# A change to a kernel

A Trainium2 kernel in Tile for eight cores. Each change is traced through the code before it is run; then its result is given, and at the end why.

## The inputs

From the reference program:

~~~python
kernel_name = 'mk_conv_preact_d2_conv_nchw32_r4_3a4aba'
~~~

The reference program's inputs, by name, type and shape, before any split over the cores:

~~~text
x: bfloat16 [8, 32, 128, 128]
L0_conv_weight: bfloat16 [32, 32, 3, 3]
L0_conv_bias: bfloat16 [32]
L1_conv_weight1: bfloat16 [32, 32, 36]
L1_conv_weight2: bfloat16 [32, 32, 36]
~~~

## The kernel

This version passes the check below.

~~~python
from contextlib import ExitStack
import numpy as np
from concourse import mybir
import concourse.bass as bass
from concourse.libnrt import PhysicalAddress, get_dma_mask_from_physical, logical_to_physical_core_id
A = mybir.AluOpType
AF = mybir.ActivationFunctionType
X = mybir.AxisListType.X
BF = mybir.dt.bfloat16
F32 = mybir.dt.float32
F16 = mybir.dt.float16
EPS = 1e-5
TAPS = [
    ((1, 1), [(0, 1.0)]),
    ((1, 2), [(15, 0.0317460335791111), (22, 0.9682539701461792)]),
    ((1, 0), [(18, 0.01587301678955555), (19, 0.01587301678955555), (25, 0.4841269850730896), (26, 0.4841269850730896)]),
    ((2, 1), [(16, 0.007936508394777775), (17, 0.02380952425301075), (23, 0.2420634925365448), (24, 0.726190447807312)]),
    ((0, 1), [(20, 0.02380952425301075), (21, 0.007936508394777775), (27, 0.726190447807312), (28, 0.2420634925365448)]),
]
def input_shard_spec():
    return {}
def _consts():
    k = np.arange(128)
    mg1 = (k[:, None] // 2 == k[None] // 2) / 16.0
    mg2 = ((k[:, None] % 32) // 2 == (k[None] % 32) // 2) / (64.0 * 512)
    mi2 = (k[:, None] % 32 == k[None] % 32) / (32.0 * 512)
    return np.concatenate([mg1, mg2, mi2], 1).astype(np.float32)
def kernel(tc, ins, outs):
    nc = tc.nc
    x, w0, b0, w1, w2 = (ins[k] for k in ("x", "L0_conv_weight", "L0_conv_bias", "L1_conv_weight1", "L1_conv_weight2"))
    o = outs[0]
    V, S, G, PE = nc.vector, nc.scalar, nc.gpsimd, nc.tensor
    ET = mybir.EngineType
    cn = nc.inline_tensor(_consts())
    with ExitStack() as es:
        sb = es.enter_context(tc.sbuf_pool(name="sb", bufs=1))
        tp = es.enter_context(tc.sbuf_pool(name="tp", bufs=1))
        t4 = es.enter_context(tc.sbuf_pool(name="t4", bufs=4))
        px = es.enter_context(tc.tile_pool(name="px", bufs=4, space=bass.MemoryType.PSUM))
        py = es.enter_context(tc.tile_pool(name="py", bufs=4, space=bass.MemoryType.PSUM))
        def T(shape, dt, name):
            return sb.tile(shape, dt, name=name)
        def bank(pool=None):
            return (pool or px).tile([128, 512], F32, name="px" if pool in (None, px) else "py")
        pid = nc.sync.partition_id()
        prev = (pid + 7) % 8
        nxt = (pid + 1) % 8
        es.enter_context(tc.manual_schedule(engines={ET.PE, ET.DVE, ET.Activation, ET.Pool, ET.SP}))
        al1 = T([128, 8, 2, 4], F32, "al1")
        alg = [T([128, 8, 4, 2], F32, f"alg{s}") for s in range(2)]
        ali = [T([128, 8, 4, 6], F32, f"ali{s}") for s in range(2)]
        alj = [T([128, 8, 4, 2], F32, f"alj{s}") for s in range(2)]
        rb = [T([128, 8, 4, 512], BF, f"rb{s}") for s in range(2)]
        ob = [T([128, 4, 512], BF, f"ob{s}") for s in range(2)]
        bufs = [al1[:]] + [t[:] for l in (alg, ali, alj, rb) for t in l]
        cc = es.enter_context(tc.collective(replica_groups=[list(range(8))], shared_outs=bufs, sems=35))
        sem = list(cc.sems)
        wn0 = T([32, 32, 9], BF, "wn0")
        wn = T([64, 32, 36], BF, "wn")
        bn = T([32, 1], BF, "bn")
        cst = T([128, 384], F32, "cst")
        S.dma_start(out=wn0[:], in_=w0.rearrange("o i a b -> o i (a b)"))
        S.dma_start(out=bn[:], in_=b0.rearrange("(o u) -> o u", u=1))
        S.dma_start(out=cst[:], in_=cn[:, :])
        mg1, mg2, mi2 = (cst[:, 128 * i:128 * i + 128] for i in range(3))
        xq = [T([128, 22, 128], BF, f"xq{s}") for s in range(2)]
        xr = [T([128, 4, 4, 128], BF, f"xr{s}") for s in range(2)]
        xvs = [x[4 * s:4 * s + 4].rearrange("b c h w -> (b c) h w") for s in range(2)]
        xps = [x[4 * s:4 * s + 4].rearrange("b c h w -> c b h w") for s in range(2)]
        for s in range(2):
            nc.sync.dma_start(out=xq[s][:, 3:19, :], in_=xvs[s][:, bass.ds(pid * 16, 16), :])
        for s in range(2):
            nc.sync.dma_start(out=xq[s][:, 0:3, :], in_=xvs[s][:, bass.ds(prev * 16 + 13, 3), :])
            nc.sync.dma_start(out=xq[s][:, 19:22, :], in_=xvs[s][:, bass.ds(nxt * 16, 3), :])
            if s == 0:
                nc.sync.dma_start(out=wn[0:32], in_=w1[:, :, :])
                nc.sync.dma_start(out=wn[32:64], in_=w2[:, :, :])
        for s in range(2):
            for q in range(4):
                nc.sync.dma_start(out=xr[s][32 * q:32 * q + 32], in_=xps[s][:, :, bass.ds(pid * 16 + 4 * q, 4), :])
        epsb = T([128, 1], F32, "epsb")
        G.memset(epsb[:], EPS)
        warm = T([128, 1], F32, "warm")
        S.activation(warm[:], epsb[:], AF.Abs_reciprocal_sqrt)
        ones = T([128, 128], F32, "ones")
        G.memset(ones[:], 1.0)
        ident = T([128, 128], F32, "ident")
        G.affine_select(out=ident[:], in_=ones[:], pattern=[[-1, 128]], base=0, channel_multiplier=1, compare_op=A.is_equal, fill=0.0)
        idb = T([128, 128], BF, "idb")
        G.tensor_copy(idb[:], ident[:])
        idh = T([32, 32], F16, "idh")
        G.tensor_copy(idh[:], ident[0:32, 0:32])
        sel = T([32, 4, 32], F32, "sel")
        G.tensor_copy(sel[:], ident[0:32, 0:32].unsqueeze(1).to_broadcast([32, 4, 32]))
        c1536 = T([128, 1], F32, "c1536")
        G.memset(c1536[:], 1536.0)
        zero = T([128, 64], F32, "zero")
        G.memset(zero[:], 0.0)
        Q = [T([128, 22, 130], F16, f"q{s}") for s in range(2)]
        Y = [T([128, 4, 8, 130], BF, f"y{s}") for s in range(2)]
        C1 = [T([128, 18, 130], BF, f"c1_{s}") for s in range(2)]
        RL = [T([128, 18, 130], BF, f"rl{s}") for s in range(2)]
        C2 = [T([128, 4, 512], BF, f"c2_{s}") for s in range(2)]
        for s in range(2):
            G.memset(Q[s][:, :, 0:130:129], 1536.0)
            G.memset(RL[s][:, :, 0:130:129], 0.0)
            G.memset(Y[s][:, :, 2:6, 0:130:129], 0.0)
        sw1 = T([32, 1], F32, "sw1")
        V.tensor_reduce(out=sw1[:], in_=wn0[:].rearrange("p a b -> p (a b)"), axis=X, op=A.max, apply_absolute_value=True)
        dsw = T([32, 32], F32, "dsw")
        V.tensor_scalar(out=dsw[:], in0=ident[0:32, 0:32], scalar1=sw1[:], scalar2=None, op0=A.mult)
        psw = bank()
        PE.matmul(psw[:, 0:32], ones[0:32, :], dsw[:], start=True, stop=True)
        swb = T([128, 1], F32, "swb")
        V.reduce_max(out=swb[:], in_=psw[:, 0:32], axis=X)
        isw = T([128, 1], F32, "isw")
        V.reciprocal(out=isw[:], in_=swb[:])
        MAG = 12582912.0
        qf = T([32, 9, 32], F32, "qf")
        qn = T([32, 10, 32], F16, "qn")
        V.tensor_scalar(out=isw[:], in0=isw[:], scalar1=127.0, scalar2=None, op0=A.mult)
        V.tensor_scalar(out=qf[:], in0=wn0[:].rearrange("p i t -> p t i"), scalar1=isw[0:32, :], scalar2=MAG, op0=A.mult, op1=A.add)
        V.tensor_scalar(out=qf[:], in0=qf[:], scalar1=-MAG, scalar2=127.0, op0=A.add, op1=A.min)
        V.tensor_scalar(out=qn[:, 0:9, :], in0=qf[:], scalar1=-127.0, scalar2=None, op0=A.max)
        qs = T([32, 32], F32, "qs")
        V.tensor_reduce(out=qs[:], in_=qn[:, 0:9, :].rearrange("p t i -> p i t"), axis=X, op=A.add)
        V.tensor_scalar(out=qn[:, 9, :], in0=qs[:], scalar1=-1.0, scalar2=None, op0=A.mult)
        off = T([128, 512], F16, "off")
        G.memset(off[:], 1536.0)
        bnf = T([32, 1], F32, "bnf")
        G.tensor_copy(bnf[:], bn[:])
        pbq = bank()
        PE.matmul(pbq[:, 0:1], sel[:].rearrange("p g c -> p (g c)"), bnf[:], start=True, stop=True)
        bcor = T([128, 1], F32, "bcor")
        S.activation(bcor[:], pbq[:, 0:1], AF.Identity)
        pid_g = nc.gpsimd.partition_id()
        mtab = T([128, 2, 8], F32, "mtab")
        G.memset(mtab[:], 1.0)
        G.memset(mtab[:, 0, 0:1], 0.0)
        G.memset(mtab[:, 1, 7:8], 0.0)
        mk = T([128, 2], F32, "mk")
        G.tensor_copy(mk[:], mtab[:, :, bass.ds(pid_g, 1)].rearrange("p a u -> p (a u)"))
        cmk = T([128, 2], F32, "cmk")
        G.tensor_scalar(out=cmk[:], in0=mk[:], scalar1=-1.0, scalar2=1.0, op0=A.mult, op1=A.add)
        bch = T([128, 2], F32, "bch")
        G.tensor_scalar(out=bch[:], in0=mk[:], scalar1=bcor[:], scalar2=0.0, op0=A.mult, op1=A.add)
        cmq = T([128, 2], F32, "cmq")
        G.tensor_scalar(out=cmq[:], in0=cmk[:], scalar1=1536.0, scalar2=None, op0=A.mult)
        st1 = T([128, 2, 4], F32, "st1")
        own = [xq[s][:, 3:19, :].rearrange("p h w -> p (h w)") for s in range(2)]
        for s in range(2):
            for k, op in ((2, A.max), (3, A.min)):
                jm = tp.tile([128, 2048], BF, name="jm")
                V.tensor_scalar(out=jm[:], in0=own[s], scalar1=1.0, scalar2=None, op0=A.mult, op1=op, accum_out=st1[:, s, k:k + 1])
        V.tensor_scalar(out=st1[:, :, 3], in0=st1[:, :, 3], scalar1=-1.0, scalar2=None, op0=A.mult)
        WL0 = T([128, 9, 32], F16, "WL0")
        WL9 = T([128, 4, 32], F16, "WL9")
        WL = [T([128, 5, 32], BF, f"WLd{i}") for i in range(2)]
        junk = T([128, 512], BF, "junk")
        G.memset(junk[:], 0.0)
        def warmup(p, n):
            for _ in range(n):
                PE.matmul(p[:], junk[:, 0:128], junk[:], start=True, stop=True)
        def spread(dst, src, row, e, taps, rep=None):
            p0 = bank()
            for t in range(taps + (rep is not None)):
                for g in range(4):
                    PE.matmul(p0[32 * g:32 * g + 32, 32 * t:32 * t + 32], src[row:row + 32, t, :], e, start=True, stop=True)
            S.activation(dst[:].rearrange("p t o -> p (t o)"), p0[:, 0:32 * taps], AF.Identity)
            if rep is not None:
                S.activation(rep[:], p0[:, 32 * taps:32 * taps + 32].unsqueeze(1).to_broadcast([128, 4, 32]), AF.Identity)
        pf = bank()
        for s in range(2):
            for j in range(16):
                PE.matmul(pf[:, 128 * s:128 * s + 128], own[s][:, 128 * j:128 * j + 128], idb[:], start=j == 0, stop=j == 15)
            jk = tp.tile([128, 2048], BF, name="jk")
            S.activation(jk[:], own[s], AF.Square, scale=float(1.0 / np.sqrt(2048.0)), accum_out=st1[:, s, 1:2])
        fs = T([128, 256], F32, "fs")
        S.activation(fs[:], pf[:, 0:256], AF.Identity, scale=1.0 / 2048)
        pm1 = bank()
        for s in range(2):
            PE.matmul(pm1[:, s:s + 1], fs[:, 128 * s:128 * s + 128], ones[:, 0:1], start=True, stop=True)
        S.activation(st1[:, :, 0], pm1[:, 0:2], AF.Identity)
        spread(WL0, qn, 0, idh[:], 9, WL9)
        def exch(al, st, k):
            cc.remote_dma_broadcast_einops(al, st, remote_sem=sem[k], repeat="R p f -> S p R f")
            cc.wait_inc(sem[k], 16, acquire=[al])
        def fl(ap):
            return ap.rearrange("p r a b -> p r (a b)")
        exch(fl(al1[:]), st1[:].rearrange("p s k -> p (s k)"), 0)
        xe = [T([128, 2, 2, 128], BF, f"xe{s}") for s in range(2)]
        ye = [T([128, 2, 2, 128], BF, f"ye{s}") for s in range(2)]
        def xbias(s):
            for i in range(4):
                v = xr[s][:, i]
                G.tensor_scalar(out=v, in0=v, scalar1=1.0, scalar2=bcor[:], op0=A.mult, op1=A.add)
        def xbias_edge(s):
            for e, j in ((0, 1), (1, 19)):
                G.tensor_scalar(out=xe[s][:, e], in0=xq[s][:, j:j + 2, :], scalar1=mk[:, e:e + 1], scalar2=bch[:, e:e + 1], op0=A.mult, op1=A.add)
        xbias(0)
        xbias_edge(0)
        acc = T([64, 5, 32], F32, "acc")
        kn = T([64, 5, 32], BF, "kn")
        for n in range(4):
            for t, (_, terms) in enumerate(TAPS):
                if n < len(terms):
                    k, c = terms[n]
                    dst = kn[:, t, :] if n == len(terms) - 1 else acc[:, t, :]
                    if n == 0:
                        V.tensor_scalar(out=dst, in0=wn[:, :, k], scalar1=c, scalar2=None, op0=A.mult)
                    else:
                        V.scalar_tensor_tensor(out=dst, in0=wn[:, :, k], scalar=c, in1=acc[:, t, :], op0=A.mult, op1=A.add)
        def moments(pref, mat, al, pool=None):
            n, k = al.shape[2], al.shape[3]
            pg = bank(pool)
            PE.matmul(pg[:, 0:8 * n * k], mat, al.rearrange("p r s k -> p (r s k)"), start=True, stop=True)
            mm = T([128, n, 2], F32, pref + "mm")
            V.tensor_reduce(out=mm[:], in_=pg[:, 0:8 * n * k].rearrange("p (r s k) -> p s k r", r=8, s=n)[:, :, 0:2, :], axis=X, op=A.add)
            nv = T([128, n], F32, pref + "nv")
            V.tensor_tensor(out=nv[:], in0=mm[:, :, 0], in1=mm[:, :, 0], op=A.mult)
            V.tensor_tensor(out=nv[:], in0=mm[:, :, 1], in1=nv[:], op=A.subtract)
            sd = T([128, n], F32, pref + "sd")
            S.activation(sd[:], nv[:], AF.Abs_reciprocal_sqrt, bias=epsb[:])
            return mm, sd
        def recip(pref, sd, n):
            return sd
        mx = T([128, 2, 2], F32, "mx")
        V.tensor_reduce(out=mx[:], in_=al1[:, :, :, 2:4].rearrange("p r s k -> p s k r"), axis=X, op=A.max)
        pw = bank(py)
        mm1, sd1 = moments("g1", mg1, al1[:])
        for i in range(2):
            spread(WL[i], kn, 32 * i, idb[32 * i:32 * i + 32, 32 * i:32 * i + 32], 5)
        warmup(pw, 4)
        mean = mm1[:, :, 0]
        va = T([128, 2], F32, "va")
        vb = T([128, 2], F32, "vb")
        nm = T([128, 2], F32, "nm")
        V.tensor_tensor(out=va[:], in0=mx[:, :, 0], in1=mean, op=A.subtract)
        V.tensor_tensor(out=vb[:], in0=mx[:, :, 1], in1=mean, op=A.add)
        V.tensor_scalar(out=nm[:], in0=mean, scalar1=-1.0, scalar2=None, op0=A.mult)
        V.tensor_tensor(out=va[:], in0=va[:], in1=vb[:], op=A.max)
        r1 = recip("g1", sd1, 2)
        vm = T([128, 1], F32, "vm")
        V.tensor_tensor(out=va[:], in0=va[:], in1=r1[:], op=A.mult)
        V.tensor_tensor(out=vm[:], in0=va[:, 0:1], in1=va[:, 1:2], op=A.max)
        dg = T([128, 128], F32, "dg")
        V.tensor_scalar(out=dg[:], in0=ident[:], scalar1=vm[:], scalar2=None, op0=A.mult)
        pd = bank()
        PE.matmul(pd[:, 0:128], ones[:], dg[:], start=True, stop=True)
        warmup(pw, 3)
        sx = T([128, 1], F32, "sx")
        V.reduce_max(out=sx[:], in_=pd[:, 0:128], axis=X)
        isx = T([128, 1], F32, "isx")
        V.reciprocal(out=isx[:], in_=sx[:])
        qa = T([128, 2], F32, "qa")
        V.tensor_scalar(out=qa[:], in0=r1[:], scalar1=isx[:], scalar2=127.0, op0=A.mult, op1=A.mult)
        qb = T([128, 2], F32, "qb")
        for s in range(2):
            V.scalar_tensor_tensor(out=qb[:, s:s + 1], in0=nm[:, s:s + 1], scalar=qa[:, s:s + 1], in1=c1536[:], op0=A.mult, op1=A.add)
        sc = T([128, 1], F32, "sc")
        V.tensor_scalar(out=sc[:], in0=sx[:], scalar1=swb[:], scalar2=1.0 / 16129.0, op0=A.mult, op1=A.mult)
        sch = T([128, 2], F32, "sch")
        G.tensor_scalar(out=sch[:], in0=mk[:], scalar1=sc[:], scalar2=0.0, op0=A.mult, op1=A.add)
        def quant(s, part):
            def p1(lo, hi, act):
                v, i = Q[s][:, lo:hi, 1:129], xq[s][:, lo:hi, :]
                if act:
                    S.activation(v, i, AF.Identity, scale=qa[:, s:s + 1], bias=qb[:, s:s + 1])
                else:
                    V.tensor_scalar(out=v, in0=i, scalar1=qa[:, s:s + 1], scalar2=qb[:, s:s + 1], op0=A.mult, op1=A.add)
            def p2(lo, hi):
                v = Q[s][:, lo:hi, 1:129]
                V.tensor_scalar(out=v, in0=v, scalar1=1663.0, scalar2=1409.0, op0=A.min, op1=A.max)
            def mask(lo, hi, e, eng=V):
                v = Q[s][:, lo:hi, 1:129]
                eng.tensor_scalar(out=v, in0=v, scalar1=mk[:, e:e + 1], scalar2=cmq[:, e:e + 1], op0=A.mult, op1=A.add)
            if part == 0:
                if s == 0:
                    p1(14, 20, True)
                    p1(2, 14, False)
                    p2(2, 14)
                    mask(2, 3, 0)
                    p2(14, 20)
                    mask(19, 20, 1)
                else:
                    p1(2, 20, True)
                    p1(0, 2, True)
                    p1(20, 22, True)
                    p2(2, 20)
            elif part == 1:
                if s == 0:
                    for lo in (0, 20):
                        p1(lo, lo + 2, True)
                else:
                    mask(2, 3, 0)
                    mask(19, 20, 1)
            else:
                for lo in (0, 20):
                    p2(lo, lo + 2)
                for lo, e in ((0, 0), (20, 1)):
                    mask(lo, lo + 2, e, G)
        stg = [T([128, 4, 2], F32, f"stg{s}") for s in range(2)]
        def c0_mm(s, pool, warm=0):
            p = [bank(pool) for _ in range(4)]
            warmup(p[0], warm)
            def taps(lo, hi):
                for n in range(lo, hi):
                    for i in range(4):
                        rows = slice(32 * i, 32 * i + 32)
                        if n == 0:
                            PE.matmul(p[i][:], WL9[rows].rearrange("p g o -> p (g o)"), off[rows, :], start=True, stop=False)
                            continue
                        t = n - 1
                        dy, dx = t // 3, t % 3
                        for q in range(4):
                            b = 4 * q + dy
                            PE.matmul(p[i][32 * q:32 * q + 32, :], WL0[rows, t, :], Q[s][rows, b + 2:b + 6, dx:dx + 128], start=False, stop=n == 9)
            return p, taps
        def c0_edge_mm(s, pool):
            p = bank(pool)
            for n in range(10):
                t = n - 1
                dy, dx = t // 3, t % 3
                for i in range(4):
                    rows = slice(32 * i, 32 * i + 32)
                    if n == 0:
                        PE.matmul(p[rows, :], WL9[rows, 0, :], off[rows, :], start=True, stop=False)
                    else:
                        rhs = Q[s][rows, dy:dy + 20, dx:dx + 128].rearrange("p (a b) w -> p a b w", b=2)[:, 0:10:9]
                        PE.matmul(p[rows, :], WL0[rows, t, :], rhs, start=False, stop=n == 9)
            return p
        def c0_own(s, p, i):
            yo = Y[s][:, i, 2:6, 1:129]
            V.scalar_tensor_tensor(out=yo, in0=p[i][:].rearrange("p (a w) -> p a w", w=128), scalar=sc[:], in1=xr[s][:, i],
                                   op0=A.mult, op1=A.add, accum_out=stg[s][:, i, 0:1])
            jk = t4.tile([128, 4, 128], BF, name="jk4")
            S.activation(jk[:], yo, AF.Square, accum_out=stg[s][:, i, 1:2])
        def c0_halo(s):
            y = Y[s][:].rearrange("p i a w -> p i (a w)")
            nc.sync.dma_start(out=y[32:128, :, 1:259], in_=y[0:96, :, 521:779])
            nc.sync.dma_start(out=y[0:96, :, 781:1039], in_=y[32:128, :, 261:519])
        def c0_exch(s):
            exch(fl(alg[s][:]), stg[s][:].rearrange("p a b -> p (a b)"), 1 + s)
        def c0_edge(s, p):
            for e in range(2):
                V.scalar_tensor_tensor(out=ye[s][:, e], in0=p[:, 256 * e:256 * e + 256].rearrange("p (a w) -> p a w", w=128), scalar=sch[:, e:e + 1], in1=xe[s][:, e], op0=A.mult, op1=A.add)
        def c0_edge_copy(s):
            for e in range(2):
                for i in range(4):
                    d, v = Y[s][96 * e:96 * e + 32, i, 6 * e:6 * e + 2, 1:129], ye[s][32 * i:32 * i + 32, e]
                    if i < 2:
                        G.tensor_copy(d, v)
                    else:
                        S.activation(d, v, AF.Identity)
        W1s = [T([128, 4, 5, 32], BF, f"W1_{s}") for s in range(2)]
        mob = [T([128, 4, 2], BF, f"mob{s}") for s in range(2)]
        def gn2(s):
            mm, sd = moments(f"g2{s}", mg2, alg[s][:], px if s else py)
            G.tensor_tensor(out=Y[s][:, :, :, 0:130:129], in0=zero[:].rearrange("p (i a b) -> p i a b", i=4, b=2),
                            in1=mm[:, :, 0:1].unsqueeze(3).to_broadcast([128, 4, 8, 2]), op=A.add)
            for e in range(2):
                G.tensor_scalar(out=mob[s][:, :, e], in0=mm[:, :, 0], scalar1=cmk[:, e:e + 1], scalar2=0.0, op0=A.mult, op1=A.add)
            r = recip(f"g2{s}", sd, 4)
            for i in range(4):
                V.tensor_scalar(out=W1s[s][:, i], in0=WL[0][:], scalar1=r[:, i:i + 1], scalar2=None, op0=A.mult)
        def c1_own(s, pool, warm=0):
            p = [bank(pool) for _ in range(4)]
            warmup(p[0], warm)
            for t, ((dy, dx), _) in enumerate(TAPS):
                for q in range(4):
                    rows = slice(32 * q, 32 * q + 32)
                    for i in range(4):
                        last = t == 4 and q in (1, 2)
                        PE.matmul(p[q][32 * i:32 * i + 32, :], W1s[s][rows, i, t, :], Y[s][rows, i, 1 + dy:5 + dy, dx:dx + 128], start=t == 0, stop=last)
            for i in range(4):
                for q, t, e, c in ((0, 4, 0, 0), (3, 3, 1, 384)):
                    rows = slice(32 * q, 32 * q + 32)
                    PE.matmul(p[q][32 * i:32 * i + 32, c:c + 128], W1s[s][rows, i, t, :], mob[s][rows, i, e:e + 1].to_broadcast([32, 128]), start=False, stop=True)
            return p
        bsi = [T([128, 4, 6], F32, f"bsi{s}") for s in range(2)]
        def c1_post(s, p):
            def rows(q):
                return C1[s][:, 1 + 4 * q:5 + 4 * q, 1:129]
            for q in (0, 2, 1, 3):
                if q == 1:
                    V.bn_stats(out=bsi[s][:, 1, :], in_=p[1][:])
                    V.bn_stats(out=bsi[s][:, 0, :], in_=rows(0))
                    V.bn_stats(out=bsi[s][:, 2, :], in_=rows(2))
                S.activation(rows(q), p[q][:].rearrange("p (a w) -> p a w", w=128), AF.Identity)
        def c1_post2(s):
            V.bn_stats(out=bsi[s][:, 3, :], in_=C1[s][:, 13:17, 1:129])
            exch(fl(ali[s][:]), bsi[s][:].rearrange("p a b -> p (a b)"), 3 + s)
        def c1_halo(s, pool):
            p = [bank(pool) for _ in range(2)]
            for t, ((dy, dx), _) in enumerate(TAPS):
                for e, q, b in ((0, 0, 0), (1, 3, 5)):
                    rows = slice(32 * q, 32 * q + 32)
                    for i in range(4):
                        PE.matmul(p[e][32 * i:32 * i + 32, 0:128], W1s[s][rows, i, t, :], Y[s][rows, i, b + dy, dx:dx + 128], start=t == 0, stop=t == 4)
            for e in range(2):
                S.activation(C1[s][:, 17 * e, 1:129], p[e][:, 0:128], AF.Identity, scale=mk[:, e:e + 1])
        W2a = [T([128, 5, 32], BF, f"W2a{s}") for s in range(2)]
        W2b = [T([128, 5, 32], BF, f"W2b{s}") for s in range(2)]
        moi = [T([128, 2], BF, f"moi{s}") for s in range(2)]
        def in1(s):
            mv = T([128, 2], F32, f"imv{s}")
            V.bn_aggr(out=mv[:], in_=ali[s][:].rearrange("p r a b -> p (r a b)"))
            m = mv[:, 0:1]
            sd = T([128, 1], F32, f"isd{s}")
            S.activation(sd[:], mv[:, 1:2], AF.Abs_reciprocal_sqrt, bias=epsb[:])
            V.tensor_scalar(out=RL[s][:, 1:17, 1:129], in0=C1[s][:, 1:17, 1:129], scalar1=m, scalar2=0.0, op0=A.subtract, op1=A.max)
            G.tensor_scalar(out=C1[s][:, :, 0:130:129], in0=zero[:, 0:36].rearrange("p (a b) -> p a b", b=2), scalar1=1.0, scalar2=m, op0=A.mult, op1=A.add)
            G.tensor_scalar(out=moi[s][:], in0=cmk[:], scalar1=m, scalar2=0.0, op0=A.mult, op1=A.add)
            nmk = T([128, 2], F32, f"nmk{s}")
            G.tensor_scalar(out=nmk[:], in0=mk[:], scalar1=m, scalar2=-1.0, op0=A.mult, op1=A.mult)
            r = sd
            V.tensor_scalar(out=W2a[s][:], in0=WL[1][:], scalar1=r[:], scalar2=0.2, op0=A.mult, op1=A.mult)
            V.tensor_scalar(out=W2b[s][:], in0=WL[1][:], scalar1=r[:], scalar2=0.8, op0=A.mult, op1=A.mult)
            for e in range(2):
                V.tensor_scalar(out=RL[s][:, 17 * e, 1:129], in0=C1[s][:, 17 * e, 1:129], scalar1=nmk[:, e:e + 1], scalar2=0.0, op0=A.add, op1=A.max)
        stj = [T([128, 4, 2], F32, f"stj{s}") for s in range(2)]
        def c2_mm(s, pool, gate=None, warm=0, fill=0):
            p = [bank(pool) for _ in range(4)]
            for _ in range(fill):
                PE.matmul(p[0][:, 0:16], junk[:, 0:128], junk[:, 0:16], start=True, stop=True)
            if gate is not None:
                PE.matmul(p[0][:], junk[:, 0:128], gate, start=True, stop=True)
            warmup(p[0], warm)
            def part(k):
                src, w = ((C1[s], W2a[s]), (RL[s], W2b[s]))[k]
                for t, ((dy, dx), _) in enumerate(TAPS):
                    for i in range(4):
                        rows = slice(32 * i, 32 * i + 32)
                        for q in range(4):
                            PE.matmul(p[i][32 * q:32 * q + 32, :], w[rows, t, :], src[rows, 4 * q + dy:4 * q + dy + 4, dx:dx + 128], start=k == 0 and t == 0, stop=k == 1 and t == 4)
                if k == 0:
                    for i in range(4):
                        rows = slice(32 * i, 32 * i + 32)
                        for q, t, e, c in ((0, 4, 0, 0), (3, 3, 1, 384)):
                            PE.matmul(p[i][32 * q:32 * q + 32, c:c + 128], W2a[s][rows, t, :], moi[s][rows, e:e + 1].to_broadcast([32, 128]), start=False, stop=False)
            return p, part
        def c2_post(s, p):
            def sq(i, v):
                jk = t4.tile([128, 512], BF, name="jk5")
                V.scalar_tensor_tensor(out=jk[:], in0=v, scalar=1.0, in1=v, op0=A.mult, op1=A.mult, accum_out=stj[s][:, i, 1:2])
            for i in range(4):
                S.activation(C2[s][:, i, :], p[i][:], AF.Identity, accum_out=stj[s][:, i, 0:1])
                if i < 3:
                    sq(i, C2[s][:, i, :])
                else:
                    jk = t4.tile([128, 512], BF, name="jk6")
                    S.activation(jk[:], C2[s][:, i, :], AF.Square, accum_out=stj[s][:, i, 1:2])
            exch(fl(alj[s][:]), stj[s][:].rearrange("p a b -> p (a b)"), 5 + s)
        def in2(s, pool):
            mm, r = moments(f"i2{s}", mi2, alj[s][:], pool)
            ab = T([128, 4, 4], F32, f"jab{s}")
            V.scalar_tensor_tensor(out=ab[:, 1, :], in0=mm[:, :, 0], scalar=-0.8, in1=r[:], op0=A.mult, op1=A.mult)
            V.tensor_scalar(out=ab[:, 0, :], in0=r[:], scalar1=0.8, scalar2=None, op0=A.mult)
            V.tensor_scalar(out=ab[:, 2, :], in0=r[:], scalar1=0.2, scalar2=None, op0=A.mult)
            V.tensor_scalar(out=ab[:, 3, :], in0=ab[:, 1, :], scalar1=0.25, scalar2=None, op0=A.mult)
            return ab
        def fin(s, ab, mid=None):
            zs = [t4.tile([128, 512], BF, name="c2n") for _ in range(4)]
            rs = [t4.tile([128, 512], BF, name="rl2") for _ in range(4)]
            for i in range(4):
                c = C2[s][:, i, :]
                S.activation(rs[i][:], c, AF.Relu, bias=ab[:, 1, i:i + 1], scale=ab[:, 0, i:i + 1])
                if i < 3:
                    (G if i == 2 else V).tensor_scalar(out=zs[i][:], in0=c, scalar1=ab[:, 2, i:i + 1], scalar2=ab[:, 3, i:i + 1], op0=A.mult, op1=A.add)
            def addy(i):
                v = zs[i][:].rearrange("p (a w) -> p a w", w=128)
                V.tensor_tensor(out=v, in0=v, in1=Y[s][:, i, 2:6, 1:129], op=A.add)
            def addr(i):
                V.tensor_tensor(out=ob[s][:, i, :], in0=zs[i][:], in1=rs[i][:], op=A.add)
            addy(0)
            addy(1)
            addr(0)
            addr(1)
            addy(2)
            if mid is not None:
                mid()
            S.activation(zs[3][:], C2[s][:, 3, :], AF.Identity, bias=ab[:, 3, 3:4], scale=ab[:, 2, 3:4])
            addr(2)
            addy(3)
            addr(3)
        def gather(s):
            ov = o[4 * s:4 * s + 4].rearrange("i c (r q a) w -> r q c i (a w)", r=8, q=4)
            def store(src, r):
                for q in range(4):
                    (S if s and q % 2 else nc.sync).dma_start(out=ov[r, q], in_=src[32 * q:32 * q + 32])
            def pieces(r):
                return ((0, 2), (2, 4)) if r in (1, 2, 4) else ((0, 4),)
            for arm in tc.SwitchCoreId([ET.Pool, ET.SP, ET.Activation] if s else [ET.Pool, ET.SP]):
                lg = arm.logical
                r = lg % 8
                base = lg - r
                dphys = logical_to_physical_core_id(base, arm.node_id_4, trn_type="TRN2")
                pa = PhysicalAddress.from_phys(dphys)
                mask = get_dma_mask_from_physical(arm.pa.phys, dphys)
                if r == 0:
                    store(ob[s][:], 0)
                    for q in (1, 2, 4, 5, 6, 7, 3):
                        sp = logical_to_physical_core_id(base + q, arm.node_id_4, trn_type="TRN2")
                        tot = bin(get_dma_mask_from_physical(sp, dphys)).count("1")
                        cc.wait_inc(sem[7 + 7 * s + q - 1], len(pieces(q)) * tot, acquire=[rb[s][:, q]])
                        store(rb[s][:, q], q)
                else:
                    for lo, hi in pieces(r):
                        cc.remote_dma(rb[s][:, r, lo:hi].rearrange("p a b -> p (a b)"), ob[s][:, lo:hi].rearrange("p a b -> p (a b)"),
                                      remote_sem=sem[7 + 7 * s + r - 1], pid=pa.pnc, routing_id=pa.rid, dma_engine_mask=mask, local_sem=sem[21 + 7 * s + r - 1])
                    if s == 1:
                        for z in range(2):
                            cc.wait_inc(sem[21 + 7 * z + r - 1], len(pieces(r)) * bin(mask).count("1"), acquire_for_writing=[ob[z][:]], block_collective=True)
        quant(0, 0)
        pa_, ta = c0_mm(0, px, warm=4)
        ta(0, 10)
        quant(0, 1)
        quant(0, 2)
        xbias(1)
        xbias_edge(1)
        pe0 = c0_edge_mm(0, py)
        quant(1, 0)
        for i in range(4):
            c0_own(0, pa_, i)
        c0_exch(0)
        c0_halo(0)
        quant(1, 1)
        c0_edge(0, pe0)
        c0_edge_copy(0)
        quant(1, 2)
        pb_, tb = c0_mm(1, px)
        tb(0, 6)
        gn2(0)
        tb(6, 10)
        pa1 = c1_own(0, py)
        for i in range(2):
            c0_own(1, pb_, i)
        c1_post(0, pa1)
        c1_post2(0)
        c1_halo(0, py)
        for i in range(2, 4):
            c0_own(1, pb_, i)
        c0_exch(1)
        c0_halo(1)
        pe1 = c0_edge_mm(1, px)
        in1(0)
        c0_edge(1, pe1)
        c0_edge_copy(1)
        pa2, tc2 = c2_mm(0, py, warm=3)
        tc2(0)
        gn2(1)
        tc2(1)
        pb1 = c1_own(1, px)
        c2_post(0, pa2)
        c1_post(1, pb1)
        fa = in2(0, py)
        c1_post2(1)
        c1_halo(1, px)
        fin(0, fa, lambda: in1(1))
        gather(0)
        pb2, tc2 = c2_mm(1, py, ob[0][:, 0], 4, 20)
        tc2(0)
        tc2(1)
        c2_post(1, pb2)
        fin(1, in2(1, px))
        gather(1)
~~~

## The check

Each version is built for the chip and then run in the instruction-level simulator with its race detector on. The run must end, and the outputs must be finite and agree with the reference within bounds. A version can fail by a data race, a semaphore race, a deadlock, NaN or inf, wrong values, a read of memory that it has not written, or a refusal by the build. The simulator fills memory that was never written with NaN and refuses most reads of bytes that still belong to an earlier tile. Tile gives a tile its slot at its first write; tiles of one tag take their slots in the order in which the code first writes them, while other ready work may be reordered; a deadlock over slots is found when the kernel is built. The race detector takes semaphore waits and drains, with what follows from them, as order. Queue order serves between TensorE's matmuls and transposes, except in the row-tile case below; on another engine it does not order a compute instruction's write after an earlier compute instruction's read, whatever the distance. It also counts as data races, when nothing orders them, two engines on one PSUM bank and 32-partition quadrant, reads included; two matmuls from different row tiles of one tiling mode into one bank and quadrant; and two Pool instructions in which different Q7 cores both read or both write the same 16 partitions, the cores being counted from each operand's start partition. A wait on an engine's compute instruction covers its earlier compute instructions. Most reads of SBUF or PSUM bytes last written under another tensor's name are refused, padding included.

## Change 1, to the kernel above

~~~diff
--- before.py
+++ after.py
@@ -61,14 +61,15 @@
         cst = T([128, 384], F32, "cst")
         S.dma_start(out=wn0[:], in_=w0.rearrange("o i a b -> o i (a b)"))
         S.dma_start(out=bn[:], in_=b0.rearrange("(o u) -> o u", u=1))
-        S.dma_start(out=cst[:], in_=cn[:, :])
         mg1, mg2, mi2 = (cst[:, 128 * i:128 * i + 128] for i in range(3))
         xq = [T([128, 22, 128], BF, f"xq{s}") for s in range(2)]
         xr = [T([128, 4, 4, 128], BF, f"xr{s}") for s in range(2)]
         xvs = [x[4 * s:4 * s + 4].rearrange("b c h w -> (b c) h w") for s in range(2)]
         xps = [x[4 * s:4 * s + 4].rearrange("b c h w -> c b h w") for s in range(2)]
         for s in range(2):
-            nc.sync.dma_start(out=xq[s][:, 3:19, :], in_=xvs[s][:, bass.ds(pid * 16, 16), :])
+            for h in (0, 8):
+                nc.sync.dma_start(out=xq[s][:, 3 + h:11 + h, :], in_=xvs[s][:, bass.ds(pid * 16 + h, 8), :])
+        nc.sync.dma_start(out=cst[:], in_=cn[:, :])
         for s in range(2):
             nc.sync.dma_start(out=xq[s][:, 0:3, :], in_=xvs[s][:, bass.ds(prev * 16 + 13, 3), :])
             nc.sync.dma_start(out=xq[s][:, 19:22, :], in_=xvs[s][:, bass.ds(nxt * 16, 3), :])
@@ -118,13 +119,12 @@
         MAG = 12582912.0
         qf = T([32, 9, 32], F32, "qf")
         qn = T([32, 10, 32], F16, "qn")
-        V.tensor_scalar(out=isw[:], in0=isw[:], scalar1=127.0, scalar2=None, op0=A.mult)
-        V.tensor_scalar(out=qf[:], in0=wn0[:].rearrange("p i t -> p t i"), scalar1=isw[0:32, :], scalar2=MAG, op0=A.mult, op1=A.add)
-        V.tensor_scalar(out=qf[:], in0=qf[:], scalar1=-MAG, scalar2=127.0, op0=A.add, op1=A.min)
-        V.tensor_scalar(out=qn[:, 0:9, :], in0=qf[:], scalar1=-127.0, scalar2=None, op0=A.max)
+        isq = T([32, 1], F32, "isq")
+        G.tensor_scalar(out=isq[:], in0=isw[0:32, :], scalar1=127.0, scalar2=0.0, op0=A.mult, op1=A.add)
+        G.tensor_scalar(out=qf[:], in0=wn0[:].rearrange("p i t -> p t i"), scalar1=isq[:], scalar2=MAG, op0=A.mult, op1=A.add)
+        G.tensor_scalar(out=qf[:], in0=qf[:], scalar1=-MAG, scalar2=127.0, op0=A.add, op1=A.min)
+        G.tensor_scalar(out=qn[:, 0:9, :], in0=qf[:], scalar1=-127.0, scalar2=0.0, op0=A.max, op1=A.add)
         qs = T([32, 32], F32, "qs")
-        V.tensor_reduce(out=qs[:], in_=qn[:, 0:9, :].rearrange("p t i -> p i t"), axis=X, op=A.add)
-        V.tensor_scalar(out=qn[:, 9, :], in0=qs[:], scalar1=-1.0, scalar2=None, op0=A.mult)
         off = T([128, 512], F16, "off")
         G.memset(off[:], 1536.0)
         bnf = T([32, 1], F32, "bnf")
@@ -147,12 +147,13 @@
         cmq = T([128, 2], F32, "cmq")
         G.tensor_scalar(out=cmq[:], in0=cmk[:], scalar1=1536.0, scalar2=None, op0=A.mult)
         st1 = T([128, 2, 4], F32, "st1")
+        sth = T([128, 2, 3], F32, "sth")
         own = [xq[s][:, 3:19, :].rearrange("p h w -> p (h w)") for s in range(2)]
-        for s in range(2):
-            for k, op in ((2, A.max), (3, A.min)):
+        chunks = [(own[0][:, 0:1024], sth[:, 0, :]), (own[0][:, 1024:2048], sth[:, 1, :]), (own[1], st1[:, 1, 1:4])]
+        for v, d in chunks:
+            for k, sg in ((1, 1.0), (2, -1.0)):
                 jm = tp.tile([128, 2048], BF, name="jm")
-                V.tensor_scalar(out=jm[:], in0=own[s], scalar1=1.0, scalar2=None, op0=A.mult, op1=op, accum_out=st1[:, s, k:k + 1])
-        V.tensor_scalar(out=st1[:, :, 3], in0=st1[:, :, 3], scalar1=-1.0, scalar2=None, op0=A.mult)
+                V.tensor_scalar(out=jm[:, 0:v.shape[1]], in0=v, scalar1=sg, scalar2=None, op0=A.mult, op1=A.max, accum_out=d[:, k:k + 1])
         WL0 = T([128, 9, 32], F16, "WL0")
         WL9 = T([128, 4, 32], F16, "WL9")
         WL = [T([128, 5, 32], BF, f"WLd{i}") for i in range(2)]
@@ -161,8 +162,8 @@
         def warmup(p, n):
             for _ in range(n):
                 PE.matmul(p[:], junk[:, 0:128], junk[:], start=True, stop=True)
-        def spread(dst, src, row, e, taps, rep=None):
-            p0 = bank()
+        def spread(dst, src, row, e, taps, rep=None, pool=None):
+            p0 = bank(pool)
             for t in range(taps + (rep is not None)):
                 for g in range(4):
                     PE.matmul(p0[32 * g:32 * g + 32, 32 * t:32 * t + 32], src[row:row + 32, t, :], e, start=True, stop=True)
@@ -170,24 +171,27 @@
             if rep is not None:
                 S.activation(rep[:], p0[:, 32 * taps:32 * taps + 32].unsqueeze(1).to_broadcast([128, 4, 32]), AF.Identity)
         pf = bank()
-        for s in range(2):
-            for j in range(16):
-                PE.matmul(pf[:, 128 * s:128 * s + 128], own[s][:, 128 * j:128 * j + 128], idb[:], start=j == 0, stop=j == 15)
+        for n, (v, d) in enumerate(chunks):
             jk = tp.tile([128, 2048], BF, name="jk")
-            S.activation(jk[:], own[s], AF.Square, scale=float(1.0 / np.sqrt(2048.0)), accum_out=st1[:, s, 1:2])
-        fs = T([128, 256], F32, "fs")
-        S.activation(fs[:], pf[:, 0:256], AF.Identity, scale=1.0 / 2048)
-        pm1 = bank()
-        for s in range(2):
-            PE.matmul(pm1[:, s:s + 1], fs[:, 128 * s:128 * s + 128], ones[:, 0:1], start=True, stop=True)
-        S.activation(st1[:, :, 0], pm1[:, 0:2], AF.Identity)
-        spread(WL0, qn, 0, idh[:], 9, WL9)
+            S.activation(jk[:, 0:v.shape[1]], v, AF.Square, scale=float(1.0 / np.sqrt(2048.0)), accum_out=d[:, 0:1])
+            m = n // 2
+            for j in range(v.shape[1] // 128):
+                PE.matmul(pf[:, 128 * m:128 * m + 128], idb[:], v[:, 128 * j:128 * j + 128], start=n != 1 and j == 0, stop=n != 0 and j == v.shape[1] // 128 - 1)
+            if n > 0:
+                fs = tp.tile([128, 128], F32, name="fs")
+                S.activation(fs[:], pf[:, 128 * m:128 * m + 128], AF.Identity, scale=1.0 / 2048, accum_out=st1[:, m, 0:1])
+        G.tensor_tensor(out=st1[:, 0, 1:2], in0=sth[:, 0, 0:1], in1=sth[:, 1, 0:1], op=A.add)
+        for k in (1, 2):
+            G.tensor_scalar(out=st1[:, 0, k + 1:k + 2], in0=sth[:, 0, k:k + 1], scalar1=sth[:, 1, k:k + 1], scalar2=0.0, op0=A.max, op1=A.add)
         def exch(al, st, k):
             cc.remote_dma_broadcast_einops(al, st, remote_sem=sem[k], repeat="R p f -> S p R f")
             cc.wait_inc(sem[k], 16, acquire=[al])
         def fl(ap):
             return ap.rearrange("p r a b -> p r (a b)")
         exch(fl(al1[:]), st1[:].rearrange("p s k -> p (s k)"), 0)
+        V.tensor_reduce(out=qs[:], in_=qn[:, 0:9, :].rearrange("p t i -> p i t"), axis=X, op=A.add)
+        V.tensor_scalar(out=qn[:, 9, :], in0=qs[:], scalar1=-1.0, scalar2=None, op0=A.mult)
+        spread(WL0, qn, 0, idh[:], 9, WL9)
         xe = [T([128, 2, 2, 128], BF, f"xe{s}") for s in range(2)]
         ye = [T([128, 2, 2, 128], BF, f"ye{s}") for s in range(2)]
         def xbias(s):
@@ -199,17 +203,6 @@
                 G.tensor_scalar(out=xe[s][:, e], in0=xq[s][:, j:j + 2, :], scalar1=mk[:, e:e + 1], scalar2=bch[:, e:e + 1], op0=A.mult, op1=A.add)
         xbias(0)
         xbias_edge(0)
-        acc = T([64, 5, 32], F32, "acc")
-        kn = T([64, 5, 32], BF, "kn")
-        for n in range(4):
-            for t, (_, terms) in enumerate(TAPS):
-                if n < len(terms):
-                    k, c = terms[n]
-                    dst = kn[:, t, :] if n == len(terms) - 1 else acc[:, t, :]
-                    if n == 0:
-                        V.tensor_scalar(out=dst, in0=wn[:, :, k], scalar1=c, scalar2=None, op0=A.mult)
-                    else:
-                        V.scalar_tensor_tensor(out=dst, in0=wn[:, :, k], scalar=c, in1=acc[:, t, :], op0=A.mult, op1=A.add)
         def moments(pref, mat, al, pool=None):
             n, k = al.shape[2], al.shape[3]
             pg = bank(pool)
@@ -217,10 +210,14 @@
             mm = T([128, n, 2], F32, pref + "mm")
             V.tensor_reduce(out=mm[:], in_=pg[:, 0:8 * n * k].rearrange("p (r s k) -> p s k r", r=8, s=n)[:, :, 0:2, :], axis=X, op=A.add)
             nv = T([128, n], F32, pref + "nv")
-            V.tensor_tensor(out=nv[:], in0=mm[:, :, 0], in1=mm[:, :, 0], op=A.mult)
-            V.tensor_tensor(out=nv[:], in0=mm[:, :, 1], in1=nv[:], op=A.subtract)
+            if n <= 2:
+                for i in range(n):
+                    V.scalar_tensor_tensor(out=nv[:, i:i + 1], in0=mm[:, i, 0:1], scalar=mm[:, i, 0:1], in1=mm[:, i, 1:2], op0=A.mult, op1=A.subtract)
+            else:
+                V.tensor_tensor(out=nv[:], in0=mm[:, :, 0], in1=mm[:, :, 0], op=A.mult)
+                V.tensor_tensor(out=nv[:], in0=nv[:], in1=mm[:, :, 1], op=A.subtract)
             sd = T([128, n], F32, pref + "sd")
-            S.activation(sd[:], nv[:], AF.Abs_reciprocal_sqrt, bias=epsb[:])
+            S.activation(sd[:], nv[:], AF.Abs_reciprocal_sqrt, bias=epsb[:], scale=-1.0)
             return mm, sd
         def recip(pref, sd, n):
             return sd
@@ -228,8 +225,6 @@
         V.tensor_reduce(out=mx[:], in_=al1[:, :, :, 2:4].rearrange("p r s k -> p s k r"), axis=X, op=A.max)
         pw = bank(py)
         mm1, sd1 = moments("g1", mg1, al1[:])
-        for i in range(2):
-            spread(WL[i], kn, 32 * i, idb[32 * i:32 * i + 32, 32 * i:32 * i + 32], 5)
         warmup(pw, 4)
         mean = mm1[:, :, 0]
         va = T([128, 2], F32, "va")
@@ -243,10 +238,8 @@
         vm = T([128, 1], F32, "vm")
         V.tensor_tensor(out=va[:], in0=va[:], in1=r1[:], op=A.mult)
         V.tensor_tensor(out=vm[:], in0=va[:, 0:1], in1=va[:, 1:2], op=A.max)
-        dg = T([128, 128], F32, "dg")
-        V.tensor_scalar(out=dg[:], in0=ident[:], scalar1=vm[:], scalar2=None, op0=A.mult)
         pd = bank()
-        PE.matmul(pd[:, 0:128], ones[:], dg[:], start=True, stop=True)
+        PE.matmul(pd[:, 0:128], vm[:].to_broadcast([128, 128]), ident[:], start=True, stop=True)
         warmup(pw, 3)
         sx = T([128, 1], F32, "sx")
         V.reduce_max(out=sx[:], in_=pd[:, 0:128], axis=X)
@@ -255,12 +248,11 @@
         qa = T([128, 2], F32, "qa")
         V.tensor_scalar(out=qa[:], in0=r1[:], scalar1=isx[:], scalar2=127.0, op0=A.mult, op1=A.mult)
         qb = T([128, 2], F32, "qb")
-        for s in range(2):
+        sc = T([128, 1], F32, "sc")
+        def qbias(s):
             V.scalar_tensor_tensor(out=qb[:, s:s + 1], in0=nm[:, s:s + 1], scalar=qa[:, s:s + 1], in1=c1536[:], op0=A.mult, op1=A.add)
-        sc = T([128, 1], F32, "sc")
-        V.tensor_scalar(out=sc[:], in0=sx[:], scalar1=swb[:], scalar2=1.0 / 16129.0, op0=A.mult, op1=A.mult)
+        qbias(0)
         sch = T([128, 2], F32, "sch")
-        G.tensor_scalar(out=sch[:], in0=mk[:], scalar1=sc[:], scalar2=0.0, op0=A.mult, op1=A.add)
         def quant(s, part):
             def p1(lo, hi, act):
                 v, i = Q[s][:, lo:hi, 1:129], xq[s][:, lo:hi, :]
@@ -279,9 +271,12 @@
                     p1(14, 20, True)
                     p1(2, 14, False)
                     p2(2, 14)
+                    p2(14, 20)
                     mask(2, 3, 0)
-                    p2(14, 20)
                     mask(19, 20, 1)
+                    qbias(1)
+                    V.tensor_scalar(out=sc[:], in0=sx[:], scalar1=swb[:], scalar2=1.0 / 16129.0, op0=A.mult, op1=A.mult)
+                    G.tensor_scalar(out=sch[:], in0=mk[:], scalar1=sc[:], scalar2=0.0, op0=A.mult, op1=A.add)
                 else:
                     p1(2, 20, True)
                     p1(0, 2, True)
@@ -299,6 +294,21 @@
                     p2(lo, lo + 2)
                 for lo, e in ((0, 0), (20, 1)):
                     mask(lo, lo + 2, e, G)
+        acc = T([64, 5, 32], F32, "acc")
+        kn = T([64, 5, 32], BF, "kn")
+        def disco():
+            for n in range(4):
+                for t, (_, terms) in enumerate(TAPS):
+                    if n < len(terms):
+                        k, c = terms[n]
+                        dst = kn[:, t, :] if n == len(terms) - 1 else acc[:, t, :]
+                        if n == 0:
+                            V.tensor_scalar(out=dst, in0=wn[:, :, k], scalar1=c, scalar2=None, op0=A.mult)
+                        else:
+                            V.scalar_tensor_tensor(out=dst, in0=wn[:, :, k], scalar=c, in1=acc[:, t, :], op0=A.mult, op1=A.add)
+        def disco_spread():
+            for i in range(2):
+                spread(WL[i], kn, 32 * i, idb[32 * i:32 * i + 32, 32 * i:32 * i + 32], 5, None, py)
         stg = [T([128, 4, 2], F32, f"stg{s}") for s in range(2)]
         def c0_mm(s, pool, warm=0):
             p = [bank(pool) for _ in range(4)]
@@ -310,7 +320,7 @@
                         if n == 0:
                             PE.matmul(p[i][:], WL9[rows].rearrange("p g o -> p (g o)"), off[rows, :], start=True, stop=False)
                             continue
-                        t = n - 1
+                        t = (3, 4, 5, 0, 1, 2, 6, 7, 8)[n - 1]
                         dy, dx = t // 3, t % 3
                         for q in range(4):
                             b = 4 * q + dy
@@ -515,10 +525,12 @@
         pa_, ta = c0_mm(0, px, warm=4)
         ta(0, 10)
         quant(0, 1)
+        disco()
         quant(0, 2)
         xbias(1)
         xbias_edge(1)
         pe0 = c0_edge_mm(0, py)
+        disco_spread()
         quant(1, 0)
         for i in range(4):
             c0_own(0, pa_, i)
~~~

### Trace

1. The diff, hunk by hunk.
 - The `cst` load moves from the ScalarE queue to the sync queue, after the own rows. Each `xq[s][:, 3:19]` load becomes two loads of 8 rows.
 - Weight quantisation (`qf`, `qn[:, 0:9]`) moves from V to G with a new `isq` [32,1]. The `qs`/`qn[:, 9]` pair moves after the first `exch`.
 - Statistics: new `sth` [128,2,3]; three chunks (1024, 1024, 2048 columns); max of the negated data replaces min.
 - The mean: the `pf` matmuls swap operands, `pm1` goes, `fs` becomes a `tp` tile [128,128] with `accum_out` into `st1`. G merges the halves.
 - `spread` gains `pool`; the WL0 spread moves after `exch`; the `kn` work becomes `disco`, with its spreads in py.
 - `moments` produces the negated variance and uses `scale=-1.0`.
 - `dg` goes; `pd` takes a broadcast `vm` as stationary operand.
 - `qb[:, 1]`, `sc` and `sch` move into `quant(0, 0)`; `p2(14, 20)` precedes both masks; the tap order changes.

2. Loads. For h=0, rows 3..10 come from `pid * 16`, count 8; for h=8, rows 11..18 come from `pid * 16 + 8`. Together they cover rows 3..18, as before. `cst` is first read by `moments("g1", mg1, ...)`, later in the code, and Tile derives that wait. Its only writer is the moved DMA.

3. Quantisation on G. Could the moved values differ, or could G wait on something behind it? `isq = isw[0:32]*127+0`; then wn0*isq+MAG goes to fp32 `qf`, -MAG with min 127, max -127 then +0 into F16. This is the same arithmetic, all in SBUF, and every operand starts at partition 0, so core k keeps partitions 16k..16k+15 across the Pool instructions. G waits for `isw` from V; V needs `psw` from PE, which needs `ones` and `ident`, written by G earlier. After that G does `bnf`, which PE needs for `pbq`; S then makes `bcor`, which G's `bch` reads. The chain has no cycle. `isw` is now left as 1/swb, and the only remaining read of it is `isq`.

4. Chunk outputs. For `d=sth[:, h, :]`, column 0 is the square sum, 1 the max, 2 the max of -x. For chunk 3, `d=st1[:, 1, 1:4]`: `d[:, 0:1]` is st1 column 1, k=1 is column 2, k=2 is column 3. These are the old meanings, since column 3 was -min. The G lines fill `st1[:, 0, 1:2]` by add and columns 2 and 3 by max (k+1 = 2, 3). Column 0 comes from `fs`. All eight st1 values are therefore written before `exch` reads them. `own[0][:, 0:1024]` is rows 3..10, the first load.

5. `jm`, `jk` and `fs` each have one slot in `tp`. `jm` is written six times by V alone; `jk` three times and `fs` twice by S alone. None is read afterwards, so no engine holds a slot that a later one needs. Half-written `jk[:, 0:1024]` is harmless without a reader.

6. The `pf` sums. The product is `idb.T @ v_chunk`, which is v itself per partition; accumulating adds the 128-column blocks.
 - n=0: j=0 start True, j=7 stop False, columns 0:128.
 - n=1: j=0 start False, j=7 stop True, same columns, 16 blocks in total.
 - n=2: m=1, j=0 start, j=15 stop, columns 128:256.
 `fs` scales by 1/2048 and sums 128 columns into `st1[:, m, 0:1]`: the mean over 2048 elements, which is what `pm1` gave.

7. Does the n=2 start damage group 0? The Trainium skill's PSUM page says `first_mm` clears bits over the whole bank, not data, and group 0 has ended by then. Does PE writing columns 128:256 while S reads 0:128 collide in the bank? The same page counts that as a collision even on disjoint columns. Tile's bank tracking serialises a same-bank pair of two engines within one tensor, and `pf` is one tile, so the n=2 matmuls follow the n=1 `fs` read. S's order is Square(1), fs(1), Square(2), fs(2); fs(1) needs only n=1 matmuls, so no circular wait forms.

8. Moved `qs`. V reads `qn[:, 0:9]` after G writes it; V then writes `qn[:, 9]`, and the spread reads taps 0..9. Pool's `exch` wait sits after G's `qn` write, so nothing local waits for the collective. `WL0` and `WL9` are written before `c0_mm`.

9. PSUM slots. px takes psw, pbq, pf, the WL0 spread (slots 0..3), then pg, pd, then four for `c0_mm(0)`. Every earlier tile has its last reader placed before it: psw by `swb`, pbq by `bcor`, pf by `fs`, WL0 by its activations, pg by `mm`, pd by `sx`. py takes pw, pe0, two disco spreads, then pg of `gn2(0)` and four of `c1_own(0)`. pw has only matmuls, already issued; pe0 is freed by `c0_edge(0)`, the spreads by S activations before `quant(1, 0)`. All precede `c1_own(0)` in text.

10. Disco order. V: `quant(0,0)`, disco, p2 of rows 0:2 and 20:22. PE: `c0_edge_mm(0)` waits for G's masks, which wait for V's p2, which wait for S's p1 in `quant(0,1)`; then the spread matmuls, then S copies `WL`. S has p1 before the copies, so the circle stays open. The two spreads use row tiles 0 and 32 in separate tiles, so no two row tiles share a bank. `WL` is first read in `gn2(0)`, later. `kn` and `acc` are defined before `disco` is called, and every tap's last term writes `kn`.

11. Moments. For n=2: (m*m) - E2 = -var per column; for n=4 the tensor forms give the same sign. The activation computes func(-1*nv + eps) = func(var + eps), matching ScalarE's `func(scale * in + bias)`. `in1` keeps its own activation with a positive variance and no scale, untouched.

12. `pd`. With lhsT[k,m]=vm[k] and rhs=ident, out[m,n]=vm[n]; formerly ones.T @ dg gave vm[n] too. Is a zero-step fp32 stationary operand allowed? It steps dim 0 by one row, with a later step of 0. The Trainium skill says access patterns carry each later dim's step as written, and fast weight load, with its own step range, excludes fp32. No stated rule is broken, though the kernel's printed matmul broadcasts so far were moving operands; a small doubt remains.

13. `quant(0, 0)`. `qbias(1)` writes `qb[:, 1:2]`, while S's p1(14,20) reads `qb[:, 0:1]`: disjoint bytes. `qb[:, 1]` precedes `quant(1, 0)`; `sc` precedes `c0_own`; `sch` on G precedes `c0_edge`. Masks on rows 2 and 19 still follow both p2 calls. The permutation (3,4,5,0,1,2,6,7,8) visits each tap once, and stop stays at n=9.

14. Weighing. No step ends in a fault. The riskiest new access is PE's write to `pf[:, 128:256]` beside S's read of `pf[:, 0:128]`; one tile name and Tile's bank-level dependency order it. Next is the broadcast stationary operand in `pd`, for which no prohibition was found. The sums and signs agree, so the forecast is a pass.

Verdict before the run: it passes the check (chance of passing: 84 in 100).

### Result

The version passed the check.

## Why change 1 passed

A near version deadlocked:

~~~text
concourse.bass_interp.DeadlockException: Deadlock detected!
Tile px_646 (needed by I-647, InstMatmult from kernel.py::169) is waiting for a slot of tag 'px' (without tag= or offset=, a tile's tag is its name) of pool 'px' (bufs=4); all of that tag's slots are held by px_422, px_423, px_424, px_425.
If the tiles on a line above must be live at the same time, raise bufs= for their tag or give some of them another tag.
Core 0, ins I-648, InstMatmult from kernel.py::169 deadlocked waiting for instruction I-647, InstMatmult from kernel.py::169 to start in instruction I-648
[cut]
~~~

From that version to this one:

~~~diff
--- before.py
+++ after.py
@@ -163,6 +163,6 @@
             for _ in range(n):
                 PE.matmul(p[:], junk[:, 0:128], junk[:], start=True, stop=True)
-        def spread(dst, src, row, e, taps, rep=None):
-            p0 = bank()
+        def spread(dst, src, row, e, taps, rep=None, pool=None):
+            p0 = bank(pool)
             for t in range(taps + (rep is not None)):
                 for g in range(4):
@@ -309,5 +309,5 @@
         def disco_spread():
             for i in range(2):
-                spread(WL[i], kn, 32 * i, idb[32 * i:32 * i + 32, 32 * i:32 * i + 32], 5)
+                spread(WL[i], kn, 32 * i, idb[32 * i:32 * i + 32, 32 * i:32 * i + 32], 5, None, py)
         stg = [T([128, 4, 2], F32, f"stg{s}") for s in range(2)]
         def c0_mm(s, pool, warm=0):
~~~

The riskiest place is the moved `disco_spread()`. It now runs after `c0_mm(0, px, warm=4)` has taken all four px banks and before any `c0_own(0, pa_, i)` has read one.

The line that keeps it right passes py: `..., 5, None, py)`, taken up by `p0 = bank(pool)`. The py tiles in write order are `pw`, `pe0` and the two spreads: four tiles for `bufs=4`, so neither spread waits for a release. The next, `gn2(0)`'s `pg`, can take the slot of `pw`, whose last matmuls lie well before.

The near version differs only in leaving the spreads in px. Its message says px_646 waits while px_422 to px_425 hold the tag; these are likely `pa_`. They are freed only by V's `c0_own`. That likely sits behind `p2(2, 20)` of `quant(1, 0)`, which needs S's `p1(2, 20, True)`. That in turn sits behind the spread's `S.activation`, which waits for the blocked matmul.

The deciding rule, from the code and the message, is that a fifth tile of a four-slot tag needs an earlier one released by work that does not depend on it. In the earlier passing kernel the spreads also used px, but stood before `c0_mm(0)`. The deadlock is found while building, so no program results.

On a chip. No chip run of this version is shown, and a pass in the simulator leaves that open.

The trace in hindsight. Step 9 decided it, with step 10: it counts the py tiles in order and names what frees the first four. Neither saw that the spreads in px would close a cycle.

Step 8 is false in "Pool's `exch` wait" and "nothing local waits for the collective": `cc.wait_inc(sem[k], 16, acquire=[al])` executes nothing on Pool, and later readers of `al1`, such as the `mx` reduce and `moments`, do wait for the count.

Step 13 is false in "still follow both p2 calls": in the earlier kernel `mask(2, 3, 0)` stood before `p2(14, 20)`, so only `mask(19, 20, 1)` followed both.

The pass settles step 12's doubt about the broadcast stationary operand, and step 7's ordering on `pf`, for the build and the simulator only.

To carry over. When a helper that takes a PSUM bank is moved between the writes and the reads of tiles that fill its tag, count the live tiles of that tag at the new place, and follow each engine's order from the waiting write to the read that frees a slot.
